# A change to a kernel

A Trainium2 kernel in Tile for eight cores. Each change is traced through the code before it is run; then its result is given, and at the end why.

## The inputs

From the reference program:

~~~python
kernel_name = 'mk_perceiver_d1_seqx_r2_53ed5f'
~~~

The reference program's inputs, by name, type and shape, before any split over the cores:

~~~text
x: bfloat16 [8, 64, 512]
ctx_1024: bfloat16 [8, 1601, 512]
L0_xattn_Wq: bfloat16 [512, 512]
L0_xattn_bq: bfloat16 [512]
L0_xattn_Wk: bfloat16 [512, 512]
L0_xattn_bk: bfloat16 [512]
L0_xattn_Wv: bfloat16 [512, 512]
L0_xattn_bv: bfloat16 [512]
L0_xattn_Wo: bfloat16 [512, 512]
L0_xattn_bo: bfloat16 [512]
L0_attn_Wl: bfloat16 [512, 512]
L0_attn_Wr: bfloat16 [512, 512]
L0_attn_att_l: bfloat16 [1, 64]
L0_attn_att_r: bfloat16 [1, 64]
L0_attn_Wf: bfloat16 [512, 512]
L0_attn_ln_gamma: bfloat16 [512]
L0_attn_ln_beta: bfloat16 [512]
L0_ffn_router_w: bfloat16 [8, 512]
L0_ffn_router_b: bfloat16 [8]
L0_ffn_w1: bfloat16 [8, 4096, 512]
L0_ffn_b1: bfloat16 [8, 4096]
L0_ffn_w2: bfloat16 [8, 512, 2048]
L0_ffn_b2: bfloat16 [8, 512]
~~~

## The kernel

This version passes the check below. Parts that the changes do not touch are left out, as marked.

~~~python
import math
import concourse.bass as bass
import concourse.tile as tile
from concourse import mybir
from concourse.masks import make_identity
BF = mybir.dt.bfloat16
F32 = mybir.dt.float32
ALU = mybir.AluOpType
ACTF = mybir.ActivationFunctionType
AX = mybir.AxisListType
ALL8 = ("core_a", "core_b", "hbm")
GROUPS = [list(range(8))]
EPS = 1e-5
S, D, T = 64, 512, 1601
NT = 12
TAIL = T - NT * 128
E, HID = 8, 256
NB = 15
CHUNKS = [(b, b + 1) for b in range(NB)]
PIECES = [(0, 2), (2, 5), (7, 8)]
PRE = 4
DIRECT = (11, 12)
NA = 5
def input_shard_spec():
    return {
        "x": (ALL8, None, None),
        "ctx_1024": (ALL8, None, None),
        "L0_ffn_w2": (None, None, ALL8),
    }
def kernel(tc: tile.TileContext, ins: dict, outs: list) -> None:
# ... lines 31 to 35 left out
    with (
        tc.sbuf_pool(name="const", bufs=1) as const,
        tc.sbuf_pool(name="big", bufs=1) as big,
        tc.sbuf_pool(name="work", bufs=1) as work,
        tc.sbuf_pool(name="rot", bufs=3) as rot,
        tc.psum_pool(name="ps", bufs=2) as psp,
        tc.psum_pool(name="pt", bufs=3) as ptp,
        tc.psum_pool(name="py", bufs=3) as pyp,
    ):
        def ps(shape, dtype=F32):
            return psp.tile(shape, dtype, name="ps", tag="ps")
        def ptt(shape, dtype=BF):
            return ptp.tile(shape, dtype, name="pt", tag="pt")
        def py(shape, dtype=F32):
            return pyp.tile(shape, dtype, name="py", tag="py")
        def copy(engine, dst, src):
            (nc.scalar.copy if engine == "act" else nc.vector.tensor_copy)(dst, src)
        stats = []
        for i in range(4):
            n = 6 if i in (0, 3) else 12
            st = const.tile([S, n + 3], F32, name=f"st{i}")
            nc.vector.memset(st[:, n : n + 2], 0.0)
            nc.vector.memset(st[:, n + 2 : n + 3], EPS * D)
            stats.append(st)
        ones = const.tile([128, 128], BF, name="ones")
        nc.vector.memset(ones[:], 1.0)
        ident = const.tile([128, 128], BF, name="ident")
        make_identity(nc, ident[:])
        def warm(n, bank=ptt):
            t = bank([128, 128], F32)
            for _ in range(n):
                nc.tensor.matmul(t[:], ones[:], ones[:], start=True, stop=True)
        def load_w(name, engine):
            t = big.tile([128, 4, D], BF, name=name)
            engine.dma_start(out=t[:], in_=ins[name].rearrange("(k p) d -> p k d", p=128))
            return t
        def load_wT(name):
            t = big.tile([128, 4, D], BF, name=name)
            nc.sync.dma_start_transpose(out=t[:], in_=ins[name][:, :])
            return t
        xt = work.tile([S, D], BF, name="xt")
        nc.sync.dma_start(out=xt[:], in_=x_d[:, :])
        core = nc.gpsimd.partition_id()
        first = nc.sync.partition_id() * HID
        rowq = const.tile([4, 128], BF, name="rowq")
# ... lines 81 to 83 left out
        ctxn = big.tile([128, NB, D], BF, name="ctxn", tag="cn")
# ... lines 85 to 90 left out
        NR = 5
        rows = const.tile([NR, 128], BF, name="rows")
# ... lines 93 to 96 left out
        bo = const.tile([1, D], BF, name="bo")
# ... lines 98 to 102 left out
        w1T = big.tile([128, E, 2, 4, HID], BF, name="w1T")
        w2n = big.tile([128, E, 4, HID], BF, name="w2n")
        w2T = big.tile([128, E, 2, D], BF, name="w2T")
        b1r = const.tile([128, E, 2, HID], BF, name="b1r")
        def load_w1T(e):
            for u in range(2):
                nc.sync.dma_start_transpose(out=w1T[:, e, u], in_=w1_d[e, bass.ds(first + 2048 * u, HID), :])
        def load_w2(engine, e):
            engine.dma_start(out=w2n[:, e], in_=w2_d[e].rearrange("(k p) h -> p k h", p=128))
        def load_w2_now(e):
            nc.vector.memset(w2n[0:1, e, 0, 0:1], 0.0)
            load_w2(nc.gpsimd, e)
        w1n = big.tile([128, E - NA, 2, 2, D], BF, name="w1n", tag="w1n")
        def load_w1n(e, *us):
            for u in us or range(2):
                nc.sync.dma_start(out=w1n[:, e - NA, u],
                                  in_=w1_d[e, bass.ds(first + 2048 * u, HID), :].rearrange("(j p) d -> p j d", p=128))
        for e in range(NA):
            load_w1T(e)
        rwn = const.tile([8, D], BF, name="rwn")
        nc.gpsimd.dma_start(out=rwn[:], in_=ins["L0_ffn_router_w"][:, :])
        gam = const.tile([S, D], BF, name="gam")
        nc.gpsimd.dma_start(out=gam[:], in_=ins["L0_attn_ln_gamma"][:].partition_broadcast(S))
        bet = const.tile([1, D], BF, name="bet")
        nc.gpsimd.dma_start(out=bet[:], in_=ins["L0_attn_ln_beta"].rearrange("(o f) -> o f", o=1))
        rbb = const.tile([S, 8], BF, name="rbb")
        nc.gpsimd.dma_start(out=rbb[:], in_=ins["L0_ffn_router_b"][:].partition_broadcast(S))
        b2 = const.tile([8, D], BF, name="b2")
        nc.gpsimd.dma_start(out=b2[:], in_=b2_d[:, :])
        def layer_norm_stats(*srcs, negated=False):
# ... lines 133 to 135 left out
            mv = rot.tile([S, 2], F32, name="mv")
            nc.vector.bn_aggr(mv[:], st[:])
            rstd = rot.tile([S, 1], F32, name="rstd")
            nc.scalar.activation(rstd[:], mv[:, 1:2], ACTF.Ln)
            nc.scalar.activation(rstd[:], rstd[:], ACTF.Exp, scale=-0.5)
            if not negated:
                return mv, rstd
            nm = rot.tile([S, 2], F32, name="nm")
            nc.vector.tensor_scalar(nm[:, 0:1], mv[:, 0:1], -1.0, None, ALU.mult)
            nc.scalar.activation(nm[:, 1:2], nm[:, 0:1], ACTF.Identity, scale=rstd[:])
            return mv, rstd, nm
        H, HX = D // 2, 320
        def normalize(dst, halves, mv, rstd, nm):
            nc.scalar.activation(dst[:, HX:], halves[1], ACTF.Identity, bias=nm[:, 1:2], scale=rstd[:])
            nc.vector.tensor_scalar(dst[:, :HX], halves[0], mv[:, 0:1], rstd[:], ALU.subtract, ALU.mult)
        def transposed(src_bf, name):
            pt = ps([128, 4, S], BF)
            for k in range(4):
                nc.tensor.transpose(pt[:, k, :], src_bf[:, 128 * k : 128 * k + 128], ident[:S, :S])
            t = work.tile([128, 4, S], BF, name=name)
            nc.vector.tensor_copy(t[:], pt[:])
            return t
        mask = const.tile([128, 4, 8], BF, name="mask")
        nc.gpsimd.memset(mask[:], 1.0)
        for sgn, base in ((1, 0), (-1, 63)):
            nc.gpsimd.affine_select(
                out=mask[:], in_=mask[:], pattern=[[128 * sgn, 4], [-64 * sgn, 8]],
                compare_op=ALU.is_ge, fill=0.0, base=base, channel_multiplier=sgn)
        sel = const.tile([8, 4, 128], BF, name="sel")
        nc.gpsimd.memset(sel[:], 1.0)
        for sgn, base in ((1, 0), (-1, 63)):
            nc.gpsimd.affine_select(
                out=sel[:], in_=sel[:], pattern=[[128 * sgn, 4], [sgn, 128]],
                compare_op=ALU.is_ge, fill=0.0, base=base, channel_multiplier=-64 * sgn)
        attb = const.tile([128, 2, 4, 8], BF, name="attb")
        rwT = const.tile([128, 4, 8], BF, name="rwT")
        sel16 = const.tile([S, 16], F32, name="sel16")
        nc.vector.tensor_reduce(out=sel16[:], in_=ident[:S, :S].rearrange("p (q i) -> p i q", i=16), axis=AX.X, op=ALU.add)
        selqm = const.tile([S, 4], F32, name="selqm")
        nc.vector.tensor_reduce(out=selqm[:], in_=ident[:S, :S].rearrange("p (q i) -> p q i", i=16), axis=AX.X, op=ALU.add)
        earlier = const.tile([128, 128], BF, name="earlier")
        nc.gpsimd.memset(earlier[:], 1.0)
        nc.gpsimd.affine_select(out=earlier[:], in_=earlier[:], pattern=[[1, 128]], compare_op=ALU.is_ge,
                                fill=0.0, base=-1, channel_multiplier=-1)
        def iota(name, shape, pattern, base=0, per_row=0, dtype=F32):
            t = const.tile(shape, dtype, name=name)
            nc.gpsimd.iota(t[:], pattern, base=base, channel_multiplier=per_row, allow_small_or_imprecise_dtypes=True)
            return t
        by128 = iota("by128", [8, 4], [[128, 4]])
        blk = iota("blk", [128, 16], [[128, 16]], base=128)
        to16 = iota("to16", [128, 16], [[1, 16]])
        to8 = iota("to8", [S, 8], [[1, 8]], dtype=mybir.dt.uint32)
        to128 = iota("to128", [128, 128], [[1, 128]], dtype=BF)
        to512 = iota("to512", [128, D], [[1, D]], base=-256, dtype=BF)
        runs = iota("runs", [128, 8 * NB], [[16, 8 * NB]], base=128)
        mine16 = const.tile([128, NB], F32, name="mine16")
        for o, n in PIECES:
            nc.gpsimd.tensor_copy(mine16[:, o : o + n], runs[:, bass.ds(core * n + 8 * o, n)])
        prior = const.tile([8, 8], BF, name="prior")
        nc.gpsimd.memset(prior[:], 128.0)
        nc.gpsimd.affine_select(out=prior[:], in_=prior[:], pattern=[[1, 8]], compare_op=ALU.is_ge, fill=0.0,
                                base=-1, channel_multiplier=-1)
        same16 = const.tile([16, 128], BF, name="same16")
        nc.vector.tensor_copy(same16[:].rearrange("p (g i) -> p g i", i=16),
                              ident[:16, :16].unsqueeze(1).to_broadcast([16, 8, 16]))
        place = const.tile([128, 2, 4], F32, name="place")
        nc.gpsimd.iota(place[:, 1], [[128, 4]], base=-256, channel_multiplier=1, allow_small_or_imprecise_dtypes=True)
        at4 = iota("at4", [128, 4], [[16, 4]], base=-256, per_row=4)
        row = iota("row", [128, 1], [[0, 1]], per_row=1, dtype=mybir.dt.int32)
        nc.vector.tensor_scalar(row[:], row[:], 15, None, ALU.bitwise_and)
        row3 = const.tile([128, 1], F32, name="row3")
        nc.vector.tensor_scalar(row3[:], row[:], -3.0, None, ALU.mult)
        nc.vector.tensor_scalar(place[:, 0], at4[:], row3[:], None, ALU.add)
        nc.gpsimd.memset(b1r[:], 0.0)
        for u in range(2):
            nc.gpsimd.dma_start(out=b1r[0:1, :, u], in_=b1_d[:, bass.ds(core * HID + 2048 * u, HID)].unsqueeze(0))
        def flip_w2(e, engine, later=False):
            pt = ptt([128, 2, 4, 128], BF)
            for j in range(2):
                for k in range(4):
                    nc.tensor.transpose(pt[:, j, k, :], w2n[:, e, k, 128 * j : 128 * j + 128], ident[:])
            evacuate = lambda: copy(engine, w2T[:, e], pt[:].rearrange("p j k d -> p j (k d)"))
            return evacuate if later else evacuate()
        def flip_w1(e, u, engine):
            pt = ptt([128, 4, 2, 128], BF)
            for j in range(2):
                for k in range(4):
                    nc.tensor.transpose(pt[:, k, j, :], w1n[:, e - NA, u, j, 128 * k : 128 * k + 128], ident[:])
            copy(engine, w1T[:, e, u], pt[:].rearrange("p k j h -> p k (j h)"))
        load_w1n(NA)
        load_w2(nc.gpsimd, E - 1)
        load_w1n(NA + 1)
        with tc.manual_schedule(engines={mybir.EngineType.PE, mybir.EngineType.DVE, mybir.EngineType.Activation}):
            warm(24)
            mv, rstd = layer_norm_stats(xt[:])
            xn = work.tile([S, D], BF, name="xn", tag="xh")
# ... lines 232 to 246 left out
            bqc = const.tile([128, 4], F32, name="bqc")
            nc.vector.tensor_copy(bqc[:], pcq[:])
            qpT = work.tile([128, 4, S], BF, name="qpT")
            nc.vector.tensor_tensor(qpT[:], pq[:], bqc[:].unsqueeze(2).to_broadcast([128, 4, S]), ALU.add)
            ctxT = big.tile([128, NB, 4, 128], BF, name="ctxT", tag="cg")
            def ctx_blocks(engine, bank, *ts):
                pt = bank([128, 2, 4, 128], BF)
                n = 128 if ts[0] < NT else TAIL
                for i, t in enumerate(ts):
                    for k in range(4):
                        nc.tensor.transpose(pt[:, i, k, :n], ctxn[:n, t, 128 * k : 128 * k + 128], ident[:n, :n])
                copy(engine, ctxT[:, ts[0] : ts[-1] + 1, :, :n], pt[:, 0 : len(ts), :, :n])
# ... lines 259 to 265 left out
            cols = const.tile([128, NR], F32, name="cols")
            nc.vector.tensor_copy(cols[:], pc)
            nc.vector.tensor_copy(rwT[:], pr)
            qkT = work.tile([128, 4, S], BF, name="qkT")
# ... lines 270 to 273 left out
            def sc(t):
                return scA[:, t, :] if t < 8 else scB[:, slot[t], :]
            def scores(*ts):
                for t in ts:
                    n = 128 if t < NT else TAIL
                    for k in range(4):
                        nc.tensor.matmul(sc(t)[:n], ctxT[:, t, k, :n], qkT[:, k, :],
                                         start=(k == 0 and t in (0, 8)), stop=(k == 3), skip_group_check=True)
# ... lines 282 to 295 left out
            def start_x2(u):
                t = py([S, (HX, D - HX)[u]])
                nc.tensor.matmul(t[:], ones[0:1, :S], bo[:, x2_cols[u]], start=True, stop=False)
                nc.tensor.matmul(t[:], ident[:S, :S], xt[:, x2_cols[u]], start=False, stop=False)
                return t
            x2 = [start_x2(0)]
            mxa = work.tile([128, S], F32, name="mxa")
            nc.vector.tensor_reduce(out=mxa[:], in_=scA[:].rearrange("p t q -> p q t"), axis=AX.X, op=ALU.max)
            mxb = work.tile([128, S], F32, name="mxb")
            nc.vector.tensor_reduce(out=mxb[:], in_=scB[:, 0:4, :].rearrange("p t q -> p q t"), axis=AX.X, op=ALU.max)
            nc.vector.tensor_tensor(mxa[:TAIL], mxa[:TAIL], scB[:TAIL, 4, :], ALU.max)
            mx = work.tile([128, S], BF, name="mx")
# ... lines 308 to 310 left out
            negm = work.tile([S, 1], BF, name="negm")
            nc.vector.tensor_reduce(out=negm[:], in_=pm[:], axis=AX.X, op=ALU.max, negate=True)
            warm(5)
            attT = work.tile([128, NT + 1, S], BF, name="attT")
# ... lines 315 to 324 left out
            asum = work.tile([128, S], BF, name="asum")
# ... lines 326 to 329 left out
            def attended(t0, t1):
                for t in range(t0, t1):
                    n = 128 if t < NT else TAIL
                    for k in range(4):
                        nc.tensor.matmul(pu[:, k, :], ctxn[:n, t, 128 * k : 128 * k + 128], attT[:n, t, :],
                                         start=(t == 0 and k == 0), stop=(t == NT), skip_group_check=True)
# ... lines 336 to 341 left out
            rs = work.tile([128, S], F32, name="rs")
            nc.vector.reciprocal(rs[:], psum[:])
            uT = work.tile([128, 4, S], BF, name="uT")
# ... lines 345 to 352 left out
            oT = work.tile([128, 4, S], BF, name="oT")
# ... lines 354 to 360 left out
            hb = work.tile([S, D], BF, name="hb")
# ... lines 362 to 373 left out
            rl = work.tile([128, 4, S], BF, name="rl")
            frT = work.tile([128, 4, S], BF, name="frT")
# ... lines 376 to 382 left out
            nm2 = work.tile([8, 1], F32, name="nm2")
            nc.vector.tensor_reduce(out=nm2[:], in_=pss[:], axis=AX.X, op=ALU.max, negate=True)
            pe = work.tile([8, S], BF, name="pe")
            se = work.tile([8, 1], F32, name="se")
            nc.scalar.activation(pe[:], pss[:], ACTF.Exp, bias=nm2[:], scale=1.0, accum_out=se[:])
            x2s = work.tile([S, D], F32, name="x2s")
# ... lines 389 to 391 left out
            rse = work.tile([8, 1], BF, name="rse")
# ... lines 393 to 406 left out
            prod = work.tile([128, 4, S], F32, name="prod", tag="yg")
            cu = work.tile([128, 4], F32, name="cu")
# ... lines 409 to 411 left out
            cT = work.tile([128, 4], BF, name="cT")
# ... lines 413 to 419 left out
            late = const.tile([1, 1], F32, name="late")
# ... lines 421 to 424 left out
            yg = work.tile([S, D], F32, name="yg", tag="yg")
# ... lines 426 to 428 left out
            x3 = work.tile([S, D], F32, name="x3")
# ... lines 430 to 434 left out
            h3 = work.tile([S, D], BF, name="h3", tag="xh")
# ... lines 436 to 442 left out
            h3T = work.tile([128, S, 4], BF, name="h3T")
            nc.vector.tensor_copy(h3T[:].rearrange("p s k -> p k s"), pth[:])
            gate = work.tile([128, 4, 8], F32, name="gate")
            hall = big.tile([128, 8, S * 4], BF, name="hall")
            xgs = big.tile([128, NB, 128, 4], BF, name="xgs", tag="cg")
            x3c = work.tile([128, 4, 64], BF, name="x3c")
            gots = [work.tile([128, 8, (hi - lo) * 64], BF, name=f"got{lo}") for lo, hi in CHUNKS]
            every = [work.tile([128, 8, 64], BF, name=f"every{q}") for q in range(4)]
            arrivals = [gate, hall, xgs, x3c, *gots, *every]
            part_all = big.tile([128, NB * D], BF, name="part_all", tag="cn")
# ... lines 453 to 455 left out
            sems = list(cc.sems)
            def send(*moves, **how):
                recv = sems.pop()
                inc = sum(cc.remote_dma_broadcast_einops(d, s, remote_sem=recv, **how) for d, s in moves)
                cc.wait_inc(recv, inc, acquire=[d for d, _ in moves])
# ... lines 461 to 463 left out
            lg = work.tile([S, 8], F32, name="lg")
            nc.vector.tensor_tensor(lg[:], pl[:], rbb[:], ALU.add)
            top = work.tile([S, 8], F32, name="top")
            nc.vector.max(out=top[:], in_=lg[:])
            at = work.tile([S, 8], mybir.dt.uint32, name="at")
            nc.vector.max_index(out=at[:], in_max=top[:], in_values=lg[:])
            mid = work.tile([S, 1], F32, name="mid")
            nc.vector.tensor_scalar(mid[:], top[:, 0:1], top[:, 1:2], -0.5, ALU.add, ALU.mult)
            th = work.tile([S, 8], F32, name="th")
            nc.scalar.activation(th[:], lg[:], ACTF.Tanh, bias=mid[:])
            pick = work.tile([S, 2, 8], F32, name="pick")
            nc.vector.tensor_tensor(pick[:], to8[:].unsqueeze(1).to_broadcast([S, 2, 8]),
                                    at[:, 0:2].unsqueeze(2).to_broadcast([S, 2, 8]), ALU.is_equal)
            nc.vector.tensor_scalar(th[:], th[:], 0.5, 0.5, ALU.mult, ALU.add)
            nc.vector.tensor_tensor(pick[:, 0], pick[:, 0], pick[:, 1], ALU.add)
            mine = work.tile([S, 8], F32, name="mine")
            nc.vector.tensor_tensor(mine[:], pick[:, 0], th[:], ALU.mult)
            send(*((gate[:, q], mine[16 * q : 16 * q + 16, :]) for q in range(4)), repeat="R i f -> S (R i) f")
            send((hall[:], h3T[:].rearrange("p s k -> p (s k)")), repeat="R p f -> S p R f")
            for e, u in ((E - 1, 0), (E - 1, 1)):
                nc.vector.memset(w1n[0:1, e - NA, u, 0, 0:1], 0.0)
# ... lines 485 to 488 left out
            mineb = work.tile([S, 8], BF, name="mineb")
            nc.vector.tensor_copy(mineb[:], mine[:])
            flip_w2(4, "act")
            for u in range(2):
                flip_w1(NA, u, "act")
            warm(16, ps)
            pmt = py([8, S], BF)
            nc.tensor.transpose(pmt[:], mineb[:], ident[:S, :S])
            picked = work.tile([128, 4, 8], BF, name="picked")
            nc.vector.tensor_scalar(picked[:], gate[:], 0.0, None, ALU.is_gt)
            mineT = work.tile([8, S], BF, name="mineT")
            nc.vector.tensor_copy(mineT[:], pmt[:])
            count = py([8, 4])
            for q in range(4):
                nc.tensor.matmul(count[:], picked[:, q], ones[:, 0:4], start=(q == 0), stop=(q == 3))
            ahead = py([128, 4, 8])
            nc.tensor.matmul(ahead[:], earlier[:], picked[:], start=True, stop=True)
            for q in range(3):
                nc.tensor.matmul(ahead[:, q + 1 :], ones[:], picked[:, q].unsqueeze(1).to_broadcast([128, 3 - q, 8]),
                                 start=False, stop=True, skip_group_check=True)
            over = work.tile([8, 4], F32, name="over")
            blocks = work.tile([8, 1], BF, name="blocks")
            with nc.allow_low_precision("whole numbers"):
                nc.vector.scalar_tensor_tensor(over[:], count[:], 0.0, by128[:], ALU.add, ALU.is_gt, accum_out=blocks[:])
            nc.tensor.matmul(ahead[:], blocks[:].to_broadcast([8, 128]), prior[:].unsqueeze(1).to_broadcast([8, 4, 8]),
                             start=False, stop=True, skip_group_check=True)
            first_p = py([1, 8])
            nc.tensor.matmul(first_p[:], blocks[:], prior[:], start=True, stop=True)
            pos = work.tile([128, 4, 8], F32, name="pos")
            nc.vector.scalar_tensor_tensor(pos[:], ahead[:], 128.0, picked[:], ALU.add, ALU.mult)
            I32 = mybir.dt.int32
            two = work.tile([128, 2, 4], I32, name="two")
            both_p = work.tile([128, 4], I32, name="both_p")
            with nc.allow_low_precision("whole numbers"):
                nc.vector.tensor_reduce(out=two[:, 0], in_=pos[:], axis=AX.X, op=ALU.max)
                nc.vector.tensor_reduce(out=both_p[:], in_=pos[:], axis=AX.X, op=ALU.add)
                nc.vector.tensor_tensor(two[:, 1], both_p[:], two[:, 0], ALU.subtract)
            low = work.tile([128, 2, 4], I32, name="low")
            nc.vector.tensor_scalar(low[:], two[:], 15, None, ALU.bitwise_and)
            high = work.tile([128, 2, 4], I32, name="high")
            is_low = work.tile([128, 2, 4, 16], BF, name="is_low")
            is_high = work.tile([128, 2, 4, NB], BF, name="is_high")
            nc.vector.tensor_scalar(high[:], two[:], -16, None, ALU.bitwise_and)
            nc.vector.tensor_tensor(is_low[:], to16[:].unsqueeze(1).unsqueeze(1).to_broadcast([128, 2, 4, 16]),
                                    low[:].unsqueeze(3).to_broadcast([128, 2, 4, 16]), ALU.is_equal)
            nc.vector.tensor_tensor(is_high[:], mine16[:].unsqueeze(1).unsqueeze(1).to_broadcast([128, 2, 4, NB]),
                                    high[:].unsqueeze(3).to_broadcast([128, 2, 4, NB]), ALU.is_equal)
            nc.vector.tensor_tensor(is_low[:], is_low[:],
                                    place[:, 0].unsqueeze(1).unsqueeze(3).to_broadcast([128, 2, 4, 16]), ALU.mult)
            flip_w1(NA + 1, 0, "act")
            flip_w2(7, "act")
            pb2 = py([S, D])
            nc.tensor.matmul(pb2[:], mineT[:], b2[:], start=True, stop=True)
            pidx = ps([16, NB])
            for c in range(2):
                for q in range(4):
                    nc.tensor.matmul(pidx[:], is_low[:, c, q], is_high[:, c, q],
                                     start=(c == 0 and q == 0), stop=(c == 1 and q == 3))
            idx1 = work.tile([16, NB], BF, name="idx1")
            nc.vector.tensor_copy(idx1[:], pidx[:])
            pidx8 = ps([128, NB])
            nc.tensor.matmul(pidx8[:], same16[:], idx1[:], start=True, stop=True)
            idx = work.tile([128, NB], mybir.dt.uint16, name="idx")
            nc.vector.tensor_scalar(idx[:], pidx8[:], 2.0, 512.0, ALU.mult, ALU.add)
            mine_x = work.tile([128, 16 * NB, 4], BF, name="mine_x")
            def words(t):
                return t.bitcast(I32).rearrange("p (s k) -> p s k", k=2)
            ge = work.tile([1, NB, E], F32, name="ge")
            nc.vector.scalar_tensor_tensor(ge[:], blk[0:1, 0:NB].unsqueeze(2).to_broadcast([1, NB, E]), -128.0,
                                           first_p[:].unsqueeze(1).to_broadcast([1, NB, E]), ALU.add, ALU.is_ge)
            eno = work.tile([1, NB], F32, name="eno")
            nc.vector.tensor_reduce(out=eno[:], in_=ge[:], axis=AX.X, op=ALU.add)
            enoi = work.tile([1, NB], I32, name="enoi")
            nc.vector.tensor_scalar(enoi[:], eno[:], -1.0, 0.0, ALU.add, ALU.max)
            flip_w1(NA + 1, 1, "act")
            flip_w1(E - 1, 0, "dve")
            flip_w1(E - 1, 1, "act")
            def owners():
                offi = work.tile([128, 2, 4], I32, name="offi")
                nc.vector.tensor_scalar(offi[:], two[:], 127, None, ALU.bitwise_and)
                off = work.tile([128, 2, 4], F32, name="off")
                nc.vector.tensor_copy(off[:], offi[:])
                bno = work.tile([128, 2, 4], F32, name="bno")
                nc.vector.tensor_tensor(bno[:], two[:], off[:], ALU.subtract)
                top_e = work.tile([128, 4, 8], F32, name="top_e")
                nc.vector.tensor_tensor(top_e[:], pos[:], two[:, 0].unsqueeze(2).to_broadcast([128, 4, 8]), ALU.is_equal)
                nc.vector.tensor_tensor(top_e[:], top_e[:], gate[:], ALU.mult)
                g2 = work.tile([128, 2, 4], F32, name="g2")
                nc.vector.tensor_reduce(out=g2[:, 0], in_=top_e[:], axis=AX.X, op=ALU.add)
                gsum = work.tile([128, 4], F32, name="gsum")
                nc.vector.tensor_reduce(out=gsum[:], in_=gate[:], axis=AX.X, op=ALU.add)
                nc.vector.tensor_tensor(g2[:, 1], gsum[:], g2[:, 0], ALU.subtract)
                is_blk = work.tile([128, 2, 4, 16], BF, name="is_blk")
                nc.vector.tensor_tensor(is_blk[:], blk[:].unsqueeze(1).unsqueeze(1).to_broadcast([128, 2, 4, 16]),
                                        bno[:].unsqueeze(3).to_broadcast([128, 2, 4, 16]), ALU.is_equal)
                val = work.tile([128, 2, 4, 2, 16], BF, name="val")
                nc.vector.tensor_tensor(val[:, :, :, 0], is_blk[:],
                                        place[:, 1].unsqueeze(1).unsqueeze(3).to_broadcast([128, 2, 4, 16]), ALU.mult)
                nc.vector.tensor_tensor(val[:, :, :, 1], is_blk[:], g2[:].unsqueeze(3).to_broadcast([128, 2, 4, 16]), ALU.mult)
                return off, val
            is_off = work.tile([128, 2, 4, 128], BF, name="is_off", tag="yg")
            tg = work.tile([128, 2, 16], F32, name="tg")
            def owners_of(c, off):
                for q in range(4):
                    nc.vector.tensor_scalar(is_off[:, c, q], to128[:], off[:, c, q : q + 1], None, ALU.is_equal)
            def owners_end(val):
                ptg = ptt([128, 2, 16], F32)
                for c in range(2):
                    for q in range(4):
                        nc.tensor.matmul(ptg[:], is_off[:, c, q], val[:, c, q],
                                         start=(c == 0 and q == 0), stop=(c == 1 and q == 3))
                nc.vector.tensor_copy(tg[:], ptg[:])
            off, val = owners()
            flip_w2(5, "act")
            flip_w2(6, "dve")
            x3b = work.tile([S, D], BF, name="x3b")
            nc.vector.tensor_tensor(x3b[:], pb2[:], x3[:], ALU.add)
            nc.gpsimd.indirect_copy(words(mine_x[:].rearrange("p s k -> p (s k)")), words(hall[:].rearrange("p r f -> p (r f)")),
                                    idx[:], i_know_this_is_slow=True)
            def send_picked(o, n):
                send((xgs[:, o : o + n].rearrange("p b s k -> p (b s k)").rearrange("p (r f) -> p r f", r=8),
                      mine_x[:, 16 * o : 16 * (o + n)].rearrange("p s k -> p (s k)")), repeat="R p f -> S p R f")
            send_picked(*PIECES[0])
            send_picked(*PIECES[1])
            values = nc.values_load_multi_w_load_instructions(
                enoi[0:1, :], engines=[mybir.EngineType.PE], min_val=0, max_val=E - 1,
                skip_runtime_bounds_check_because="a count of true comparisons with 8 values, less 1 and at least 0")[1]
            b1b = big.tile([128, 2 * (E - NA), 2, 2 * HID], BF, name="b1b", tag="w1n")
            b1b = b1b[:].rearrange("p e u h -> p (e u h)")[:, : 2 * E * HID].rearrange("p (e u h) -> p e u h", e=E, u=2)
            for u in range(2):
                nc.sync.dma_start(out=b1b[:, :, u],
                                  in_=b1_d[:, bass.ds(first + 2048 * u, HID)].unsqueeze(0).to_broadcast([128, E, HID]))
            values_act = nc.values_load_multi_w_load_instructions(
                enoi[0:1, :], engines=[mybir.EngineType.Activation], min_val=0, max_val=E - 1,
                skip_runtime_bounds_check_because="a count of true comparisons with 8 values, less 1 and at least 0")[1]
            send(*((x3c[:, q], x3b[16 * q : 16 * q + 16, :]) for q in range(4)),
                 rearrange="R i (S f) -> S (R i) f", sizes={"f": 64})
            send_picked(*PIECES[-1])
            acc = py([128, 4, 64])
            gs, gTs, parts, ready = {}, {}, {}, {}
            banks = {}
            def bank(b):
                banks[b] = ps([128, 2, HID])
            def bias(b):
                bank(b)
                nc.scalar.copy(banks[b][:], b1b[:, bass.ds(values_act[b], 1)].rearrange("p o u h -> p (o u) h"))
            def up(b):
                if b < PRE:
                    if b not in banks:
                        bank(b)
                    nc.tensor.matmul(banks[b][:], ones[:], b1r[:, bass.ds(values[b], 1)], start=True, stop=False)
                both = banks[b]
                for k in range(4):
                    nc.tensor.matmul(both[:], xgs[:, b, :, k], w1T[:, bass.ds(values[b], 1), :, k, :],
                                     start=False, stop=(k == 3 or b >= PRE), skip_group_check=(b >= PRE))
                s = rot.tile([128, HID], BF, name="s")
                nc.scalar.activation(s[:], both[:, 0], ACTF.Silu)
                gs[b] = rot.tile([128, HID], BF, name="g")
                nc.vector.tensor_tensor(gs[b][:], both[:, 1], s[:], ALU.mult)
            def turn(b):
                pt = ptt([128, 2, 128], BF)
                for j in range(2):
                    nc.tensor.transpose(pt[:, j], gs[b][:, 128 * j : 128 * j + 128], ident[:])
                gTs[b] = rot.tile([128, 2, 128], BF, name="gT")
                copy("dve" if b == NB - 1 else "act", gTs[b][:], pt[:])
            def down(b):
                c = next(i for i, (lo, hi) in enumerate(CHUNKS) if lo <= b < hi)
                lo, hi = CHUNKS[c]
                if b == lo:
                    parts[c] = part_all[:, D * lo : D * hi].rearrange("p (s n f) -> p s n f", s=8, f=64)
                if b == NB - 1:
                    halves = py([128, D // 2]), ps([128, D // 2])
                    for h, yt in enumerate(halves):
                        for j in range(2):
                            nc.tensor.matmul(yt[:], gTs[b][:, j], w2T[:, bass.ds(values[b], 1), j, D // 2 * h : D // 2 * h + D // 2],
                                             start=(j == 0), stop=(j == 1))
                    for h, yt in enumerate(halves):
                        copy(("act", "dve")[h], parts[c][:, 4 * h : 4 * h + 4, 0, :], yt[:].rearrange("p (s f) -> p s f", s=4))
                    send((gots[c][:], parts[c].rearrange("p s n f -> p s (n f)")), rearrange="R p S f -> S p R f")
                    return [(c, b)]
                yt = py([128, D])
                for j in range(2):
                    nc.tensor.matmul(yt[:], gTs[b][:, j], w2T[:, bass.ds(values[b], 1), j, :], start=(j == 0), stop=(j == 1))
                nc.scalar.copy(parts[c][:, :, b - lo, :], yt[:].rearrange("p (s f) -> p s f", s=8))
                if b == hi - 1:
                    send((gots[c][:], parts[c].rearrange("p s n f -> p s (n f)")), rearrange="R p S f -> S p R f")
                    return [(c, i) for i in range(lo, hi)]
                return []
            puts, sums = {}, {}
            def place_of(b):
                puts[b] = rot.tile([128, D], BF, name="put", bufs=7)
                nc.vector.tensor_scalar(puts[b][:], to512[:], tg[:, 0, b : b + 1], tg[:, 1, b : b + 1],
                                        ALU.is_equal, ALU.mult)
            def add_up(c, b):
                lo = 64 * (b - CHUNKS[c][0])
                sums[b] = rot.tile([128, 64], BF, name="ysum")
                with nc.allow_low_precision("bf16 matmul operand"):
                    nc.vector.tensor_reduce(out=sums[b][:], in_=gots[c][:, :, lo : lo + 64].rearrange("p r f -> p f r"),
                                            axis=AX.X, op=ALU.add)
            def combine(b):
                for q in range(4):
                    nc.tensor.matmul(acc[:, q], puts[b][:, 128 * q : 128 * q + 128], sums[b][:],
                                     start=(b == 0 and q == 0), stop=(b == NB - 1), skip_group_check=True)
            due, added = [], []
            for t in range(NB + 2):
                for b in {2: (), 3: (0, 1), NB - 2: (NB - 4, NB - 3), NB - 1: (NB - 2, NB - 1)}.get(t, (t - 2,)):
                    if 3 <= t < NB:
                        place_of(b)
                if PRE <= t + 1 < NB:
                    if t < PRE:
                        bank(t)
                    bias(t + 1)
                if t < NB:
                    up(t)
                if t == 0:
                    owners_of(0, off)
                if t == 1:
                    owners_of(1, off)
                if t == 2:
                    owners_end(val)
                if t >= NB - 1 and t <= NB:
                    turn(t - 1)
                if t >= 2:
                    new = [(t + 2, *x) for x in down(t - 2)]
                if 1 <= t < NB - 1:
                    turn(t - 1)
                for b in added:
                    combine(b)
                added = []
                if due and due[0][0] <= t and t != NB - 1:
                    add_up(*due[0][1:])
                    added = [due.pop(0)[2]]
                if t >= 2:
                    due += new
            for b in added:
                combine(b)
            for _, c, b in due:
                if b in DIRECT:
                    for r in range(8):
                        for q in range(4):
                            nc.tensor.matmul(acc[:, q], puts[b][:, 128 * q : 128 * q + 128], gots[c][:, r],
                                             start=False, stop=True, skip_group_check=True)
                else:
                    add_up(c, b)
                    combine(b)
            fin = work.tile([128, 4, 64], BF, name="fin")
            for q in range(4):
                nc.vector.tensor_tensor(fin[:, q], acc[:, q], x3c[:, q], ALU.add)
                send((every[q][:], fin[:, q]), repeat="R p f -> S p R f")
            exchange_scope.__exit__(None, None, None)
            for q in range(4):
                engine = nc.scalar if q == 2 else nc.sync
                engine.dma_start(out=out[:, 16 * q : 16 * q + 16, :], in_=every[q][:].rearrange("p r f -> p (r f)"))
~~~

## The check

Each version is built for the chip and then run in the instruction-level simulator with its race detector on. The run must end, and the outputs must be finite and agree with the reference within bounds. A version can fail by a data race, a semaphore race, a deadlock, NaN or inf, wrong values, a read of memory that it has not written, or a refusal by the build. The simulator fills memory that was never written with NaN and refuses most reads of bytes that still belong to an earlier tile. Tile gives a tile its slot at its first write; tiles of one tag take their slots in the order in which the code first writes them, while other ready work may be reordered; a deadlock over slots is found when the kernel is built.

## Change 1, to the kernel above

~~~diff
--- before.py
+++ after.py
@@ -19,7 +19,8 @@
 CHUNKS = [(b, b + 1) for b in range(NB)]
 PIECES = [(0, 2), (2, 5), (7, 8)]
 PRE = 4
-DIRECT = (11, 12)
+SHARED = 8
+MIN_NB = 12
 NA = 5
 def input_shard_spec():
     return {
@@ -191,10 +192,12 @@
         mine16 = const.tile([128, NB], F32, name="mine16")
         for o, n in PIECES:
             nc.gpsimd.tensor_copy(mine16[:, o : o + n], runs[:, bass.ds(core * n + 8 * o, n)])
-        prior = const.tile([8, 8], BF, name="prior")
+        prior = const.tile([8, 9], BF, name="prior")
         nc.gpsimd.memset(prior[:], 128.0)
-        nc.gpsimd.affine_select(out=prior[:], in_=prior[:], pattern=[[1, 8]], compare_op=ALU.is_ge, fill=0.0,
+        nc.gpsimd.affine_select(out=prior[:], in_=prior[:], pattern=[[1, 9]], compare_op=ALU.is_ge, fill=0.0,
                                 base=-1, channel_multiplier=-1)
+        less = const.tile([1, 1], F32, name="less")
+        nc.gpsimd.memset(less[:], -float(MIN_NB))
         same16 = const.tile([16, 128], BF, name="same16")
         nc.vector.tensor_copy(same16[:].rearrange("p (g i) -> p g i", i=16),
                               ident[:16, :16].unsqueeze(1).to_broadcast([16, 8, 16]))
@@ -510,10 +513,22 @@
             blocks = work.tile([8, 1], BF, name="blocks")
             with nc.allow_low_precision("whole numbers"):
                 nc.vector.scalar_tensor_tensor(over[:], count[:], 0.0, by128[:], ALU.add, ALU.is_gt, accum_out=blocks[:])
-            nc.tensor.matmul(ahead[:], blocks[:].to_broadcast([8, 128]), prior[:].unsqueeze(1).to_broadcast([8, 4, 8]),
+            nc.tensor.matmul(ahead[:], blocks[:].to_broadcast([8, 128]), prior[:, 0:8].unsqueeze(1).to_broadcast([8, 4, 8]),
                              start=False, stop=True, skip_group_check=True)
-            first_p = py([1, 8])
+            first_p = py([1, 9])
             nc.tensor.matmul(first_p[:], blocks[:], prior[:], start=True, stop=True)
+            I32 = mybir.dt.int32
+            morei = work.tile([1, 1], I32, name="morei")
+            nc.scalar.activation(morei[:], first_p[:, 8:9], ACTF.Relu, bias=less[:], scale=1.0 / 128)
+            arms = {}
+            def choose_arm(engine):
+                value = nc.values_load_multi_w_load_instructions(
+                    morei[0:1, :], engines=[engine], min_val=0, max_val=NB - MIN_NB,
+                    skip_runtime_bounds_check_because="at most NB blocks of 128 are in use, and relu keeps it from falling below 0")[1][0]
+                arms[engine] = value
+                tc.switch_hint({engine: value}, NB - MIN_NB + 1, label="blocks")
+            choose_arm(mybir.EngineType.Activation)
+            choose_arm(mybir.EngineType.Pool)
             pos = work.tile([128, 4, 8], F32, name="pos")
             nc.vector.scalar_tensor_tensor(pos[:], ahead[:], 128.0, picked[:], ALU.add, ALU.mult)
             I32 = mybir.dt.int32
@@ -537,13 +552,14 @@
                                     place[:, 0].unsqueeze(1).unsqueeze(3).to_broadcast([128, 2, 4, 16]), ALU.mult)
             flip_w1(NA + 1, 0, "act")
             flip_w2(7, "act")
-            pb2 = py([S, D])
-            nc.tensor.matmul(pb2[:], mineT[:], b2[:], start=True, stop=True)
+            choose_arm(mybir.EngineType.PE)
             pidx = ps([16, NB])
             for c in range(2):
                 for q in range(4):
                     nc.tensor.matmul(pidx[:], is_low[:, c, q], is_high[:, c, q],
                                      start=(c == 0 and q == 0), stop=(c == 1 and q == 3))
+            pb2 = py([S, D])
+            nc.tensor.matmul(pb2[:], mineT[:], b2[:], start=True, stop=True)
             idx1 = work.tile([16, NB], BF, name="idx1")
             nc.vector.tensor_copy(idx1[:], pidx[:])
             pidx8 = ps([128, NB])
@@ -555,11 +571,12 @@
                 return t.bitcast(I32).rearrange("p (s k) -> p s k", k=2)
             ge = work.tile([1, NB, E], F32, name="ge")
             nc.vector.scalar_tensor_tensor(ge[:], blk[0:1, 0:NB].unsqueeze(2).to_broadcast([1, NB, E]), -128.0,
-                                           first_p[:].unsqueeze(1).to_broadcast([1, NB, E]), ALU.add, ALU.is_ge)
+                                           first_p[:, 0:8].unsqueeze(1).to_broadcast([1, NB, E]), ALU.add, ALU.is_ge)
             eno = work.tile([1, NB], F32, name="eno")
             nc.vector.tensor_reduce(out=eno[:], in_=ge[:], axis=AX.X, op=ALU.add)
             enoi = work.tile([1, NB], I32, name="enoi")
             nc.vector.tensor_scalar(enoi[:], eno[:], -1.0, 0.0, ALU.add, ALU.max)
+            choose_arm(mybir.EngineType.DVE)
             flip_w1(NA + 1, 1, "act")
             flip_w1(E - 1, 0, "dve")
             flip_w1(E - 1, 1, "act")
@@ -621,8 +638,7 @@
             values_act = nc.values_load_multi_w_load_instructions(
                 enoi[0:1, :], engines=[mybir.EngineType.Activation], min_val=0, max_val=E - 1,
                 skip_runtime_bounds_check_because="a count of true comparisons with 8 values, less 1 and at least 0")[1]
-            send(*((x3c[:, q], x3b[16 * q : 16 * q + 16, :]) for q in range(4)),
-                 rearrange="R i (S f) -> S (R i) f", sizes={"f": 64})
+            nb = NB
             send_picked(*PIECES[-1])
             acc = py([128, 4, 64])
             gs, gTs, parts, ready = {}, {}, {}, {}
@@ -633,14 +649,14 @@
                 bank(b)
                 nc.scalar.copy(banks[b][:], b1b[:, bass.ds(values_act[b], 1)].rearrange("p o u h -> p (o u) h"))
             def up(b):
-                if b < PRE:
+                if b < PRE or b == SHARED:
                     if b not in banks:
                         bank(b)
                     nc.tensor.matmul(banks[b][:], ones[:], b1r[:, bass.ds(values[b], 1)], start=True, stop=False)
                 both = banks[b]
                 for k in range(4):
                     nc.tensor.matmul(both[:], xgs[:, b, :, k], w1T[:, bass.ds(values[b], 1), :, k, :],
-                                     start=False, stop=(k == 3 or b >= PRE), skip_group_check=(b >= PRE))
+                                     start=False, stop=(k == 3 or (b >= PRE and b != SHARED)), skip_group_check=(b >= PRE and b != SHARED))
                 s = rot.tile([128, HID], BF, name="s")
                 nc.scalar.activation(s[:], both[:, 0], ACTF.Silu)
                 gs[b] = rot.tile([128, HID], BF, name="g")
@@ -650,13 +666,13 @@
                 for j in range(2):
                     nc.tensor.transpose(pt[:, j], gs[b][:, 128 * j : 128 * j + 128], ident[:])
                 gTs[b] = rot.tile([128, 2, 128], BF, name="gT")
-                copy("dve" if b == NB - 1 else "act", gTs[b][:], pt[:])
+                copy("dve" if b == nb - 1 else "act", gTs[b][:], pt[:])
             def down(b):
                 c = next(i for i, (lo, hi) in enumerate(CHUNKS) if lo <= b < hi)
                 lo, hi = CHUNKS[c]
                 if b == lo:
                     parts[c] = part_all[:, D * lo : D * hi].rearrange("p (s n f) -> p s n f", s=8, f=64)
-                if b == NB - 1:
+                if b == nb - 1:
                     halves = py([128, D // 2]), ps([128, D // 2])
                     for h, yt in enumerate(halves):
                         for j in range(2):
@@ -688,17 +704,17 @@
             def combine(b):
                 for q in range(4):
                     nc.tensor.matmul(acc[:, q], puts[b][:, 128 * q : 128 * q + 128], sums[b][:],
-                                     start=(b == 0 and q == 0), stop=(b == NB - 1), skip_group_check=True)
+                                     start=(b == 0 and q == 0), stop=(b == nb - 1), skip_group_check=True)
             due, added = [], []
-            for t in range(NB + 2):
-                for b in {2: (), 3: (0, 1), NB - 2: (NB - 4, NB - 3), NB - 1: (NB - 2, NB - 1)}.get(t, (t - 2,)):
-                    if 3 <= t < NB:
+            def step(t):
+                for b in {2: (), 3: (0, 1), nb - 2: (nb - 4, nb - 3), nb - 1: (nb - 2, nb - 1)}.get(t, (t - 2,)):
+                    if 3 <= t < nb:
                         place_of(b)
-                if PRE <= t + 1 < NB:
-                    if t < PRE:
+                if PRE <= t + 1 < nb and t + 1 != SHARED:
+                    if t < PRE or t == SHARED:
                         bank(t)
                     bias(t + 1)
-                if t < NB:
+                if t < nb:
                     up(t)
                 if t == 0:
                     owners_of(0, off)
@@ -706,35 +722,49 @@
                     owners_of(1, off)
                 if t == 2:
                     owners_end(val)
-                if t >= NB - 1 and t <= NB:
+                if t == 7:
+                    send(*((x3c[:, q], x3b[16 * q : 16 * q + 16, :]) for q in range(4)),
+                         rearrange="R i (S f) -> S (R i) f", sizes={"f": 64})
+                if t >= nb - 1 and t <= nb:
                     turn(t - 1)
                 if t >= 2:
                     new = [(t + 2, *x) for x in down(t - 2)]
-                if 1 <= t < NB - 1:
+                if 1 <= t < nb - 1:
                     turn(t - 1)
                 for b in added:
                     combine(b)
-                added = []
-                if due and due[0][0] <= t and t != NB - 1:
+                added.clear()
+                if due and due[0][0] <= t and t != nb - 1:
                     add_up(*due[0][1:])
-                    added = [due.pop(0)[2]]
+                    added.append(due.pop(0)[2])
                 if t >= 2:
-                    due += new
-            for b in added:
-                combine(b)
-            for _, c, b in due:
-                if b in DIRECT:
-                    for r in range(8):
-                        for q in range(4):
-                            nc.tensor.matmul(acc[:, q], puts[b][:, 128 * q : 128 * q + 128], gots[c][:, r],
-                                             start=False, stop=True, skip_group_check=True)
-                else:
-                    add_up(c, b)
+                    due.extend(new)
+            for t in range(SHARED):
+                step(t)
+            state = (banks, gs, gTs, parts, puts, sums, due, added, sems)
+            saved = [type(part)(part) for part in state]
+            for arm in tc.Switch(arms, NB - MIN_NB + 1, hint="blocks"):
+                nb = MIN_NB + arm
+                for part, before in zip(state, saved):
+                    part.clear()
+                    (part.update if isinstance(part, dict) else part.extend)(before)
+                for t in range(SHARED, nb + 2):
+                    step(t)
+                for b in added:
                     combine(b)
-            fin = work.tile([128, 4, 64], BF, name="fin")
-            for q in range(4):
-                nc.vector.tensor_tensor(fin[:, q], acc[:, q], x3c[:, q], ALU.add)
-                send((every[q][:], fin[:, q]), repeat="R p f -> S p R f")
+                for _, c, b in due:
+                    if b in (nb - 4, nb - 3):
+                        for r in range(8):
+                            for q in range(4):
+                                nc.tensor.matmul(acc[:, q], puts[b][:, 128 * q : 128 * q + 128], gots[c][:, r],
+                                                 start=False, stop=True, skip_group_check=True)
+                    else:
+                        add_up(c, b)
+                        combine(b)
+                fin = work.tile([128, 4, 64], BF, name="fin")
+                for q in range(4):
+                    nc.vector.tensor_tensor(fin[:, q], acc[:, q], x3c[:, q], ALU.add)
+                    send((every[q][:], fin[:, q]), repeat="R p f -> S p R f")
             exchange_scope.__exit__(None, None, None)
             for q in range(4):
                 engine = nc.scalar if q == 2 else nc.sync
~~~

### Trace

**Step 1. The diff in order.**
- `DIRECT` goes; `SHARED = 8` and `MIN_NB = 12` come.
- `prior` becomes [8, 9] bf16, and its `affine_select` pattern becomes `[[1, 9]]`. `less` [1, 1] is set to -12 on GpSimd.
- The `ahead` matmul reads `prior[:, 0:8]`. `first_p` is [1, 9]. `morei` [1, 1] int32 is new. `choose_arm` loads it on Activation, Pool, PE and DVE.
- `pb2` moves behind the `pidx` matmuls (tags py and ps).
- `ge` reads `first_p[:, 0:8]`.
- The `x3c` send moves from before the loop to t == 7, changing the order of `sems.pop()`.
- `up(8)` takes its bias by matmul from `b1r`; `bias(8)` goes.
- `NB` becomes `nb` in `turn`, `down`, `combine` and `step`.
- The loop splits: t = 0..7 shared, the rest in four arms of `tc.Switch`, with `fin` and the `every` sends inside.

**Step 2. Is the block count right?** The condition is `base=-1, channel_multiplier=-1`, so an entry stays where j - p - 1 >= 0. Column 8 holds 128 on p = 0..7, and columns 0 to 7 hold what they held before. Hence `first_p[0, 8]` = 128 × total blocks, and `scale=1.0 / 128` with bias -12 gives total - 12 exactly. Relu clamps below 0. There are 64 × 8 rows with two picks each, 1024 in all, so at most 8 full and 7 partial blocks: 15. The arm lies in 0..3, matching `NB - MIN_NB + 1` = 4 arms. The values are whole numbers, so int32 conversion does not depend on rounding mode.

**Step 3. Operands and first writers.** `first_p` is PSUM, readable by ScalarE; `morei` and `less` are SBUF. `less` is written by its memset well before the activation. `morei` is written before every load of it. The matmul reading `prior[:, 0:8]` now has a row of 9 bf16, but its partitions still come from dim 0 and its start is aligned. ScalarE and VectorE both read the `first_p` bank. The Trainium skill's PSUM page counts even two reads as a collision, and dependencies tracked per bank order the pair within this one tile.

**Step 4. Can the register loads form a cycle?** ACT runs `morei` before the evacuation of `flip_w1(NA + 1, 0, "act")`. PE issues `first_p` before that flip's transposes, and PE's load sits after `flip_w2(7, "act")`. PE waits on ACT's `morei`, which waits on `first_p`, already earlier on PE. DVE's load follows `enoi`. No edge points backward.

**Step 5. Does moving `pb2` upset the py slots?** The order stays `pmt`, `count`, `ahead`, `first_p`, `pb2`, `acc` on three slots. `first_p` takes `pmt`'s slot after `mineT`, `pb2` takes `count`'s after `over`, and `acc` takes `ahead`'s after `pos`. `pidx` and `pidx8` keep their order in ps. `x3b` reads `pb2` later on DVE. Closed by `over` and `pos`, which precede on DVE.

**Step 6. Is the shared prefix independent of nb?** With nb = 15, t = 0..7 reaches none of the keys 13 and 14. With nb = 12 the keys would be 10 and 11, also above 7. `turn(t - 1)` runs in its early form while t < 11. `copy("dve" if b == nb - 1 ...)` does not fire for b <= 6. `combine` has `start` only at b = 0, t = 5. At t = 7, `t + 1 != SHARED` is false, so no bank 8 crosses into the arms. The prefix suits every arm.

**Step 7. First arm trip, t = 8.** 9 < nb and 9 != 8, so `bank(8)` is called, then `bias(9)` makes bank 9 and ACT writes it. `up(8)` finds 8 in `banks`, starts with `b1r` under `start=True`, and stops at k = 3. ACT's write of bank 9 takes the slot of bank 6, whose readers belong to t = 6. Bank 8 takes bank 7's slot, free after `gs[7]`. Both ACT and PE can therefore proceed. `b1r` is zero except row 0, so the ones product adds the bias once. For b = 9 the flags are `start=False` onto ACT-written data, which needs set `has_written` bits. Do the preceding matmuls leave them set? `up(6)` or `up(7)` wrote all 512 columns of the same bank on 128 partitions, so the Trainium skill's PSUM rule gives accumulation. The same holds for later banks.

**Step 8. Middle and last trips, nb = 12.** `due` pops b4 at t = 8, b5 at 9, b6 at 10, none at 11, b7 at 12, b8 at 13. `added` then holds b8, combined after the loop. `due` keeps 9, 10, 11; 9 is in `(nb - 4, nb - 3)` and goes through `gots` directly. Every block 0..11 is counted once. Puts: b7 at t = 9, b8 and b9 at 10, b10 and b11 at 11. On seven slots b10 reuses b3's (combined at t = 8) and b11 reuses b4's (combined at t = 9).

For nb = 15, t = 16 pops b11 and leaves 12, 13, 14, with 12 direct. The old constant (11, 12) equals (nb - 4, nb - 3), so the arithmetic agrees.

**Step 9. Python state between arms.** `saved` copies nine containers before the first arm, and each arm does `part.clear()` then refills the same objects, so the closures see the reset. `added.clear()` and `due.extend(new)` mutate rather than rebind, so `step` needs no nonlocal. `nb` is a local of `kernel` that the nested functions read at call time. `new` is bound when t >= 2.

**Step 10. Tiles across arms.** `gs[7]`, `gTs[6]`, puts and sums from the prefix are read in all four arms. In arm 0, `g` for b = 10 takes the slot of b = 7 with three buffers. Would later arms' reads of `gs[7]` hold that slot for ever, or find it overwritten? At run time only one arm executes, and within it `turn(7)` at t = 8 precedes `up(10)`. Slot bookkeeping must be restored per alternative; the printed lines do not show how `tc.Switch` does that. No printed line contradicts it, but this remains open.

**Step 11. Sends.** The `x3c` send comes at t = 7; `x3c` is first read by `fin`, and `x3b` is written before the loop. `sems` is restored per arm, so nb = 12 uses fewer pops than 15 and never more than the old program. The arm follows from gathered `gate`, which each core receives in full, so all cores choose the same arm and pair the same semaphores. The lines that define `cc` are left out.

**Step 12. Unused blocks.** If fewer than 12 blocks are in use, arm 0 still computes 12, and `tg` places nothing for the empty ones. Blocks from nb upward are empty since total <= nb in the chosen arm, so dropping their contribution removes only zeros. Their `gots` are not read.

**Step 13. Weighing.** Arithmetic, bank use, bookkeeping and cross-core agreement close on printed lines. The riskiest new access is the read of `gs[7]` in each arm against the slot taken by `g` of block 10. In a run it is closed by `turn(t - 1)` at t = 8 before `up(10)`, while the build's treatment of alternatives leaves a residual chance of a slot deadlock. The forecast is a pass.

Verdict before the run: it passes the check (chance of passing: 68 in 100).

### Result

The version deadlocked.

~~~text
concourse.bass_interp.DeadlockException: Deadlock detected!
Tile put_1575 (needed by I-1576, InstTensorScalarPtr from kernel.py::696) is waiting for a slot of tag 'put' (without tag= or offset=, a tile's tag is its name) of pool 'rot' (bufs=7); all of that tag's slots are held by put_1391, put_1420, put_1449, put_1513, put_1542, put_1544, put_1573.
If the tiles on a line above must be live at the same time, raise bufs= for their tag or give some of them another tag.
Core 0, ins I-1584, InstTensorTensor from kernel.py::663 deadlocked waiting for instruction I-1576, InstTensorScalarPtr from kernel.py::696 to start in instruction I-1584
Core 0, ins I-1601, InstMatmult from kernel.py::667 deadlocked waiting for instruction I-1584, InstTensorTensor from kernel.py::663 to complete in instruction I-1601
Core 0, ins I-1602, InstMatmult from kernel.py::667 deadlocked waiting for instruction I-1584, InstTensorTensor from kernel.py::663 to complete in instruction I-1602
Core 0, ins I-1602, InstMatmult from kernel.py::667 deadlocked waiting for instruction I-1601, InstMatmult from kernel.py::667 to start in instruction I-1602
Core 0, ins I-1604, InstTensorCopy from kernel.py::53 deadlocked waiting for instruction I-1601, InstMatmult from kernel.py::667 to complete in instruction I-1604
Core 0, ins I-1604, InstTensorCopy from kernel.py::53 deadlocked waiting for instruction I-1602, InstMatmult from kernel.py::667 to complete in instruction I-1604
Core 0, ins I-1604, InstTensorCopy from kernel.py::53 deadlocked waiting for instruction I-1584, InstTensorTensor from kernel.py::663 to start in instruction I-1604
Core 0, ins I-1606, InstMatmult from kernel.py::687 deadlocked waiting for instruction I-1602, InstMatmult from kernel.py::667 to start in instruction I-1606
Core 0, ins I-1607, InstMatmult from kernel.py::687 deadlocked waiting for instruction I-1606, InstMatmult from kernel.py::687 to start in instruction I-1607
[cut]
~~~

## Trying a fix

The message says `put_1575`, needed by I-1576, finds all seven `put` slots held. By the allocation spacing, these are likely blocks 3, 4, 5, 7, 8, 9 and 10; the waiting tile is block 11 with nb = 12. `place_of` allocates puts 3 to 5 before the Switch, but their `combine` calls stand inside every arm, so their slots stay held throughout an arm. Four slots remain. Block 10 can take block 6's slot after `combine(6)` at t = 11. Block 11 needs block 7's, but `add_up(7)` comes at t = 12, behind `place_of(11)` on DVE. Splitting `step` at `SHARED` set this off. Three carried puts plus five indispensable arm puts require eight slots; raising `bufs` preserves the split and order. The message is cut.

~~~diff
--- before.py
+++ after.py
@@ -693,5 +693,5 @@
             puts, sums = {}, {}
             def place_of(b):
-                puts[b] = rot.tile([128, D], BF, name="put", bufs=7)
+                puts[b] = rot.tile([128, D], BF, name="put", bufs=8)
                 nc.vector.tensor_scalar(puts[b][:], to512[:], tg[:, 0, b : b + 1], tg[:, 1, b : b + 1],
                                         ALU.is_equal, ALU.mult)
~~~

Eight slots leave five for an arm. With nb = 12, block 11 can wait for `combine(6)`, which PE reaches without the blocked DVE work; nb = 13, 14 and 15 also peak at five indispensable puts. One carried `g`, `gT` and `ysum` leave two slots each, enough by the same count. The new slot costs 1 KiB per partition against an SBUF total not fully printed. A hidden Switch or exchange fault is the other risk; a pass remains more likely. Chance of passing: 76 in 100.

The patched version was refused by the build.

~~~text
ValueError: Not enough space for pool "rot" with 13.15625 kb per partition, max_allocated=0 in MemoryType.SB. There was 12.90625 kb per partition left
Pool allocated at kernel.py:41
~~~

### A second try, on top of the first

The first cause is not refuted, but its patch fell short: the build stopped on space before slots were tested. Pool `rot` asks for 13.15625 KiB per partition and 12.90625 KiB is left, a shortage of 0.25 KiB. The printed tags make up the request: `put` 8 × 1 KiB, then `s`, `g` and `gT` 3 × 0.5 KiB each, `ysum` 0.375 KiB, and `mv`, `rstd` and `nm` 0.28125 KiB together. The eighth put added 1 KiB. This repair keeps those eight slots, so it has to free 0.25 KiB. `g`, `gT` and `ysum` each carry a tile into the arms, so they need three slots. `s` carries none: its one reader, the product in the same `up`, follows directly. Two slots suffice, freeing 0.5 KiB.

~~~diff
--- before.py
+++ after.py
@@ -658,5 +658,5 @@
                     nc.tensor.matmul(both[:], xgs[:, b, :, k], w1T[:, bass.ds(values[b], 1), :, k, :],
                                      start=False, stop=(k == 3 or (b >= PRE and b != SHARED)), skip_group_check=(b >= PRE and b != SHARED))
-                s = rot.tile([128, HID], BF, name="s")
+                s = rot.tile([128, HID], BF, name="s", bufs=2)
                 nc.scalar.activation(s[:], both[:, 0], ACTF.Silu)
                 gs[b] = rot.tile([128, HID], BF, name="g")
~~~

The pool falls to 12.65625 KiB, 0.25 KiB under what is left. Silu of block b now waits for the product of block b - 2, which stands two trips earlier on DVE, ahead of every put that could wait, so no cycle arises. The eight put slots still close the deadlock by count. What remains is a fault in the Switch arms or the exchange that the deadlock and space refusal kept hidden. Chance of passing: 76 in 100.

The patched version passed the check.

The run confirms that eight `put` slots and two `s` slots pass the build and the simulator; the patched version was not run on a chip. It cures the fault. It gives up the third `s` slot, so silu of block b waits for the product of block b - 2. "so they need three slots" is false of `ysum`: each `combine` precedes the next `add_up`, so two suffice, though that frees only 0.125 KiB. Nor does it follow for `g` and `gT`: with two slots, the product of block b would wait for `turn(b - 1)` and the copy into `gTs[b]` for the matmuls of `down(b - 1)`, and neither of these needs the write that waits for it. Two slots for those tags were not run.

## Why change 1 failed

The rule is Tile's release rule: a tile's slot comes free only after all its accessors, and during the build the readers in all four arms count. `added` leaves the prefix as [3], so `combine(3)` too belongs to the arms. In the straight loop before the change, block 4 had a single `combine`, at t = 9, so its slot could come free before block 11 was placed at t = 13.

On a chip. The build stops while the instructions are being ordered, so no program exists and nothing reaches a chip.

The trace in hindsight. Step 8 is false: "b10 reuses b3's (combined at t = 8) and b11 reuses b4's (combined at t = 9)". It assumed that the combine in the same arm frees the slot, though puts 3 and 4 still had readers in the three later arms.

Step 10 listed "puts" among the tiles read in all four arms, then counted only `gs[7]` and answered with "At run time only one arm executes". Slots are assigned while building, where all four arms are present. The count was available from the printed code: `bufs=7`, minus three carried puts, leaves four, while blocks 7 to 11 all need a slot before `combine(7)`, which sits behind `turn(11)`.

Step 13 did leave a residual slot deadlock, but named the `g` tag as the riskiest access. With one `gs` tile carried, that tag still has two slots for the arm, and the patched version passes with `gs[7]` carried. By the same release rule Step 10's "`g` for b = 10 takes the slot of b = 7" is false: the slot of `gs[7]` stays held through arm 0, and block 10 takes block 8's, free after `turn(8)`.

Step 5's "`acc` takes `ahead`'s after `pos`" is false too, without effect here: `acc` gets its slot at its first write, `combine(0)` at t = 5, after the `yt` tiles of `down(0)` to `down(3)`.

Step 2's "at most 8 full and 7 partial blocks" is false as well: all eight experts can have a partial block, and then at most 7 blocks are full. The bound of 15 stands.

To carry over. When a loop is split into a shared prefix and switch arms, count for each rotating tag the tiles that the prefix leaves for the arms to read; treat those slots as held through an arm, and check the peak demand inside the arm against what remains. Before raising `bufs`, check the pool's total against the space left.
